# A change to a kernel

A Trainium2 kernel in raw Bass for eight cores. Each change is traced through the code before it is run; then its result is given, and at the end why.

## The inputs

The reference program's inputs, by name, type and shape, before any split over the cores:

~~~text
L0_attn_x: float32 [16, 2048, 1024]
L0_attn_W_r: float32 [1024, 1024]
L0_attn_W_k: float32 [1024, 1024]
L0_attn_W_v: float32 [1024, 1024]
L0_attn_W_w: float32 [1024, 1024]
L0_attn_W_o: float32 [1024, 1024]
L0_attn_u: float32 [16, 64]
L0_attn_tm_r: float32 [1024]
L0_attn_tm_k: float32 [1024]
L0_attn_tm_v: float32 [1024]
L0_attn_tm_w: float32 [1024]
L0_attn_ln_w: float32 [64]
L0_attn_ln_b: float32 [64]
L0_ffn_w_gate: float32 [4096, 1024]
L0_ffn_w_up: float32 [4096, 1024]
L0_ffn_w_down: float32 [1024, 4096]
~~~

## The kernel

This version passes the check below. Parts that the changes do not touch are left out, as marked.

~~~python
import contextlib
import numpy as np
import ml_dtypes
import concourse.bass as bass
import concourse.mybir as mybir
from concourse.bass_utils import run_bass_kernel_spmd
F32 = mybir.dt.float32
F16 = mybir.dt.float16
BF16 = mybir.dt.bfloat16
F8 = mybir.dt.float8e4
AF = mybir.ActivationFunctionType
ALU = mybir.AluOpType
AX = mybir.AxisListType
BQ, T, D, H, DH = 2, 2048, 1024, 16, 64
FF = 4096
NT = 16
SEQ = 8
NG = 32
EPS = 1e-5
RND = 1536.0
C4 = float(np.exp(1e-4))
MIXI = {"w": 0, "r": 1, "k": 2, "v": 3}
NCHUNK = 96
NSTG = 4
NNEG = 2
SUM_TILES = [14, 14, 14, 14, 14, 14, 12]
QNT_TILES = [12, 12, 12, 12, 12, 12, 12, 12]
Q0 = len(SUM_TILES)
LAG = 2
def build():
    nc = bass.Bass("TRN2", target_bir_lowering=False, dynamic_dma_scratch_size=2048)
    ext = lambda n, s, d=F32: nc.dram_tensor(n, s, d, kind="ExternalInput").ap()
    scr = lambda n, s, d: nc.dram_tensor(n, s, d, kind="Internal").ap()
    x_h = ext("x", [BQ * T, D])
    wf_h = {k: ext("w%st" % k, [D, D]) for k in "wrkvo"}
    wg_h, wu_h, wd_h = ext("wgt", [D, FF]), ext("wut", [D, FF]), ext("wdt", [FF, D])
    cf_h = ext("cf", [128, 306])
    cb_h = ext("cb", [128, 322], BF16)
    out_h = nc.dram_tensor("out", [BQ * T, D], F32, kind="ExternalOutput").ap()
    g8_h, u8_h, d8_h = scr("g8", [D, FF], F8), scr("u8", [D, FF], F8), scr("d8", [FF, D], F8)
    x1_h = scr("x1", [BQ * T, D], F32)
    es = contextlib.ExitStack()
    with es:
        def alloc(stack, name, shape, d):
            return stack.enter_context(nc.sbuf_tensor(name, shape, d))
        S = lambda name: es.enter_context(nc.semaphore(name))
        cf = alloc(es, "cf_s", [128, 306], F32)
        cb = alloc(es, "cb_s", [128, 322], BF16)
        wsc = alloc(es, "wsc", [128, 16], F32)
        acc = alloc(es, "acc", [128, NCHUNK], F32)
        ones, cmat, tm, up = cf[:, 0:128], cf[:, 128:258], cf[:, 258:290], cf[:, 290:298]
        lnw, lnb, eps_c, c4_c = [cf[:, 298 + i:299 + i] for i in range(4)]
        one_c = cf[:, 0:1]
        ident, bones = cb[:, 0:128], cb[:, 128:256]
        mstr, hsel = cb[:, 256:320], cb[:, 320:322]
        with contextlib.ExitStack() as ea:
            A = lambda n, s, d: alloc(ea, n, s, d)
            W = {k: A("W" + k, [128, 8, 1024], BF16) for k in "wrkvo"}
            xT = A("xT", [128, 8, 272], BF16)
            dx = A("dx", [128, 8, 256], BF16)
            mixb = [A("mix%d" % i, [128, 8, 256], BF16) for i in range(3)]
            lp = A("lp", [128, 2, 1024], F32)
            e1 = [A("e1_%d" % i, [128, 512], F32) for i in range(2)]
            e2 = [A("e2_%d" % i, [128, 8, 65], F32) for i in range(2)]
            ekb = [A("ek%d" % i, [128, 512], F32) for i in range(2)]
            xin = [A("xin%d" % i, [128, 1024], F32) for i in range(2)]
            xln = [A("xln%d" % i, [128, 1024], BF16) for i in range(2)]
            stg = [A("stg%d" % i, [128, 1024], F32) for i in range(NSTG)]
            neg = [A("neg%d" % i, [128, 1024], BF16) for i in range(NNEG)]
            q8 = [A("q8_%d" % i, [128, 1024], F8) for i in range(2)]
            rr = [A("rr%d" % i, [128, 8, 256], F32) for i in range(2)]
            rt = A("rt", [128, 8, 256], BF16)
            kt = A("kt", [128, 8, 256], BF16)
            re = [A("re%d" % i, [128, 2, 256], BF16) for i in range(2)]
            vv = A("vv", [128, 2, 1024], BF16)
            vb = A("vb", [128, 2, 1024], BF16)
            ktT = A("ktT", [128, 8, 2, 128], BF16)
            sf = [A("sf%d" % i, [128, 1024], BF16) for i in range(2)]
            st = [A("st%d" % i, [128, 512], BF16) for i in range(2)]
            st32 = A("st32", [128, 512], F32)
            osq = [A("osq%d" % i, [128, 512], BF16) for i in range(2)]
            rstd = A("rstd", [128, 512], F32)
            tt = A("tt", [128, 512], F32)
            on = A("on", [128, 8, 256], BF16)
            xr = [A("xres%d" % i, [128, 1024], F32) for i in range(2)]
            bS = A("bS", [128, 32], F32)
            hinv = A("hinv", [128, 32], F32)
            ftr = A("ftr", [128, 8, 4], F32)
            bst = A("bst", [128, 2, 12], F32)
            mv = A("mv", [128, 2, 2], F32)
            rsd = A("rsd", [128, 2], F32)
            nb = A("nb", [128, 2], F32)
            vsum = A("vsum", [128, 2, 16], F32)
        with contextlib.ExitStack() as eb:
            B = lambda n, s, d: alloc(eb, n, s, d)
            wg = B("wg_s", [128, 8, FF], F8)
            wu = B("wu_s", [128, 8, FF], F8)
            wd = B("wd_s", [128, 32, D], F8)
            x1 = [B("x1_%d" % i, [128, 1024], F32) for i in range(4)]
            hh = B("hh", [128, 1024], F32)
            hq = B("hq", [128, 1024], F16)
            hqb = B("hqb", [128, 1024], BF16)
            hqT = [B("hqT%d" % i, [128, 8, 128], BF16) for i in range(2)]
# ... lines 104 to 113 left out
            gu = [B("gu%d" % i, [128, FF], F32) for i in range(2)]
            gq = B("gq", [128, FF], F16)
            gqb = B("gqb", [128, FF], BF16)
            gqT = B("gqT", [128, 32, 128], BF16)
            sil = [B("sil%d" % i, [128, 512], F32) for i in range(2)]
        ps = es.enter_context(nc.psum_tensor("ps", [128, 4096], F32))
        def bank(b, k=1):
            return ps[:, b * 512:(b + k) * 512]
        q_c = [S("q_const%d" % i) for i in range(2)]
        q_W = {k: S("q_W" + k) for k in "wrko"}
        q_stg = [S("q_stg%d" % i) for i in range(NSTG)]
        q_xin = [S("q_xin%d" % i) for i in range(2)]
        q_T = [S("q_T%d" % i) for i in range(2)]
# ... lines 127 to 131 left out
        q_x1 = [S("q_x1_%d" % i) for i in range(4)]
        q_out = [S("q_out%d" % i) for i in range(4)]
        s_lnr, s_xln, s_w, s_l, s_re, s_rr, s_E, s_ek, s_v, s_sq, s_rstd, s_abs = [
            S("s_" + k) for k in ("lnr", "xln", "w", "l", "re", "rr", "E", "ek", "v", "sq",
                                  "rstd", "abs")]
        v_lnst, v_nb, v_col, v_mix, v_kt, v_ak, v_b, v_st, v_mask, v_t1, v_on, v_x1 = [
            S("v_" + k) for k in ("lnst", "nb", "col", "mix", "kt", "ak", "b", "st", "mask",
                                  "t1", "on", "x1")]
        v_wv, v_abs, v_acc, v_thr, v_q8 = [S("v_" + k) for k in ("wv", "abs", "acc", "thr", "q8")]
        v_vb, g_neg = S("v_vb"), S("g_neg")
        p_w, p_r, p_args, p_k, p_b, p_v, p_o, p_sc, p_kv, p_far, p_av, p_var, p_wsum = [
            S("p_" + k) for k in ("w", "r", "args", "k", "b", "v", "o", "sc", "kv", "far",
                                  "av", "var", "wsum")]
        p_of = {"w": p_w, "r": p_r, "k": p_k, "v": p_v}
        (s_ln2, s_h, s_sil) = [S("s_" + k) for k in ("ln2", "h", "sil")]
        v_st2, v_nb2, v_gu, v_out = [S("v_" + k) for k in ("st2", "nb2", "gu", "out")]
        p_gate, p_up, p_dn = [S("p_" + k) for k in ("gate", "up", "dn")]
        v_gqb, v_hqb = S("v_gqb"), S("v_hqb")
        q_gT, q_hT = S("q_gT"), S("q_hT")
        def block(h, i):
            return h[(i // 4) * 128:(i // 4 + 1) * 128, (i % 4) * 1024:(i % 4 + 1) * 1024]
        def chunk_src(i):
            j, r = i // 32, i % 32
            return rows(wd_h, r) if j == 2 else block((wg_h, wu_h)[j], r)
        def chunk_dst(i):
            j, r = i // 32, i % 32
            return rows(d8_h, r) if j == 2 else block((g8_h, u8_h)[j], r)
        def rows(h, g):
            return h[g * 128:(g + 1) * 128, :]
        def mixbuf(kind, m):
            return mixb[(4 * m + MIXI[kind]) % 3]
        def wide(w):
            return w.rearrange("(k p) o -> p k o", p=128)
        def sum_range(n):
            a = sum(SUM_TILES[:max(n, 0)])
            return range(a, a + (SUM_TILES[n] if 0 <= n < Q0 else 0))
        def qnt_count(n):
            return QNT_TILES[n - Q0] if Q0 <= n < Q0 + len(QNT_TILES) else 0
        blk = es.enter_context(nc.Block())
        @blk.sync
        def _(sy):
            for i, (dst, src) in enumerate(((cf, cf_h), (cb, cb_h))):
                sy.dma_start(out=dst[:], in_=src).then_inc(q_c[i], 16)
            def load_x(m):
                for g in range(2):
                    if m >= 1:
                        sy.wait_ge(s_xln, 2 * (m - 1) + g + 1)
                    sy.dma_start(out=xin[g][:], in_=rows(x_h, 2 * m + g)).then_inc(q_xin[g], 16)
            def turn_x(m):
                sy.wait_ge(v_col, m + 1)
                for g in range(2):
                    sy.wait_ge(s_xln, 2 * m + g + 1)
                    sy.dma_start_transpose(out=xT[:, :, 16 + 128 * g:144 + 128 * g],
                                           in_=xln[g][:]).then_inc(q_T[g], 16)
            def turn_kt(m):
                for h in range(2):
                    sy.wait_ge(v_kt, 4 * m + 2 * h + 2)
                    if m >= 1:
                        sy.wait_ge(p_kv, 4 * m)
                    sy.dma_start_transpose(
                        out=ktT[:, 4 * h:4 * h + 4, :, :].rearrange("p a b c -> p (a b) c"),
                        in_=kt[:, 4 * h:4 * h + 4, :].rearrange("p a b -> p (a b)")
                        ).then_inc(q_ktT[h], 16)
            def load_xres(n):
                for g in range(2):
                    if n >= 1:
                        sy.wait_ge(q_x1st[g], 16 * n)
                    sy.dma_start(out=xr[g][:], in_=rows(x_h, 2 * n + g)).then_inc(q_xres[g], 16)
            def store_x1(n):
                for g in range(2):
                    sy.wait_ge(v_x1, 4 * n + 2 * g + 2)
                    sy.dma_start(out=rows(x1_h, 2 * n + g), in_=xr[g][:]).then_inc(q_x1st[g], 16)
# ... lines 204 to 218 left out
            for i in range(2):
                sy.wait_ge(q_x1st[i], 16 * NT)
                sy.wait_ge(q_q8[i], 16 * (NCHUNK // 2))
            sy.wait_ge(v_on, 4 * NT)
            sy.wait_ge(p_o, 4 * NT)
# ... lines 224 to 227 left out
            def tr_h(g):
                sy.wait_ge(v_hqb, g + 1)
                if g >= 2:
                    sy.wait_ge(p_up, 8 * (g - 1))
                sy.dma_start_transpose(out=hqT[g % 2][:], in_=hqb[:]).then_inc(q_hT, 16)
            def tr_g(g):
                sy.wait_ge(v_gqb, g + 1)
                if g >= 1:
                    sy.wait_ge(p_dn, g)
                sy.dma_start_transpose(out=gqT[:], in_=gqb[:]).then_inc(q_gT, 16)
# ... lines 238 to 254 left out
            sy.wait_ge(v_out, NG)
            sy.dma_start(out=rows(out_h, NG - 1), in_=x1[(NG - 1) % 4][:]
                         ).then_inc(q_out[(NG - 1) % 4], 16)
            for i in range(4):
                sy.wait_ge(q_out[i], 16 * (NG // 4))
        @blk.gpsimd
        def _(gp):
            def stage(j, src):
                gp.dma_start(out=stg[j % NSTG][:], in_=src).then_inc(q_stg[j % NSTG], 16)
            def staged(j):
                gp.wait_ge(q_stg[j % NSTG], 16 * (j // NSTG + 1))
            def sum_free(i):
                if i < 0:
                    gp.wait_ge(v_wv, 8 + i + 1)
                elif i % 2:
                    gp.wait_ge(v_abs, i // 2 + 1)
                else:
                    gp.wait_ge(s_abs, i // 2 + 1)
            def cut(i):
                staged(8 + NCHUNK + i)
                if i >= NNEG:
                    gp.wait_ge(v_q8, i - NNEG + 1)
                gp.tensor_scalar(neg[i % NNEG][:], stg[i % NSTG][:],
                                 wsc[:, 3 + i // 32:4 + i // 32], None, ALU.is_lt
                                 ).then_inc(g_neg, 1)
            def put(i):
                gp.wait_ge(v_q8, i + 1)
                gp.dma_start(out=chunk_dst(i), in_=q8[i % 2][:]).then_inc(q_q8[i % 2], 16)
                if i + NSTG < NCHUNK:
                    stage(8 + NCHUNK + i + NSTG, chunk_src(i + NSTG))
            gp.dma_start(out=W["w"][:], in_=wide(wf_h["w"])).then_inc(q_W["w"], 16)
            gp.dma_start(out=W["r"][:], in_=wide(wf_h["r"])).then_inc(q_W["r"], 16)
            for c in range(NSTG):
                stage(c, rows(wf_h["v"], c))
            gp.dma_start(out=W["k"][:], in_=wide(wf_h["k"])).then_inc(q_W["k"], 16)
            for c in range(NSTG, 8):
                gp.wait_ge(v_wv, c - NSTG + 1)
                stage(c, rows(wf_h["v"], c))
            gp.dma_start(out=W["o"][:], in_=wide(wf_h["o"])).then_inc(q_W["o"], 16)
            for n in range(NT):
                for i in sum_range(n):
                    sum_free(i - NSTG)
                    stage(8 + i, chunk_src(i))
                if n == Q0:
                    for i in range(NSTG):
                        sum_free(NCHUNK - NSTG + i)
                        stage(8 + NCHUNK + i, chunk_src(i))
                    gp.wait_ge(v_thr, 1)
                a = sum(QNT_TILES[:max(n - Q0, 0)])
                for i in range(a, a + qnt_count(n)):
                    cut(i)
                    if i >= LAG:
                        put(i - LAG)
                if n + 1 == Q0 + len(QNT_TILES):
                    for i in range(NCHUNK - LAG, NCHUNK):
                        put(i)
        @blk.scalar
        def _(sc):
            sums = [0]
            def sum_chunk(n):
                i = sums[0]
                if i in sum_range(n):
                    sc.wait_ge(q_stg[i % NSTG], 16 * ((8 + i) // NSTG + 1))
                    sc.activation(stg[i % NSTG][:], stg[i % NSTG][:], AF.Abs,
                                  accum_out=acc[:, i:i + 1]).then_inc(s_abs, 1)
                    sums[0] += 2
            def ln_rstd(m):
                sc.wait_ge(v_lnst, m + 1)
                sc.activation(rsd[:], mv[:, :, 1], AF.Ln, bias=eps_c)
                sc.drain()
                sc.activation(rsd[:], rsd[:], AF.Exp, scale=-0.5).then_inc(s_lnr, 1)
            def ln_apply(m):
                sc.wait_ge(v_nb, m + 1)
                for g in range(2):
                    if m >= 1:
                        sc.wait_ge(q_T[g], 16 * m)
                    sc.activation(xln[g][:], xin[g][:], AF.Identity, bias=nb[:, g:g + 1],
                                  scale=rsd[:, g:g + 1]).then_inc(s_xln, 1)
            def w_evac(m, u):
                g, hf = u // 2, u % 2
                sc.wait_ge(p_w, 4 * m + u + 1)
                if u == 0 and m >= 1:
                    sc.wait_ge(p_args, 8 * m)
                sc.activation(lp[:, g, hf * 512:(hf + 1) * 512], bank(u % 2), AF.Exp, scale=-1.0
                              ).then_inc(s_w, 1)
                if hf:
                    sc.drain()
                    sc.activation(lp[:, g, :], lp[:, g, :], AF.Ln, bias=c4_c, scale=C4
                                  ).then_inc(s_l, 1)
            def r_evac(m, u):
                sc.wait_ge(p_r, 4 * m + u + 1)
                if u == 0 and m >= 2:
                    sc.wait_ge(v_on, 4 * (m - 1))
                sc.activation(rr[m % 2][:, 2 * u:2 * u + 2, :].rearrange("p a b -> p (a b)"),
                              bank(u % 2), AF.Exp, scale=-1.0).then_inc(s_re, 1)
            def r_fin(m, h):
                r = rr[m % 2][:, 4 * h:4 * h + 4, :].rearrange("p a b -> p (a b)")
                sc.drain()
                sc.activation(r, r, AF.Ln, bias=one_c)
                sc.drain()
                sc.activation(r, r, AF.Exp, scale=-1.0).then_inc(s_rr, 1)
            def decay(m, rc):
                p = rc // 2
                sc.wait_ge(p_args, 8 * m + rc + 1)
                if rc % 2 == 0 and 4 * m + p >= 2:
                    sc.wait_ge(v_ak, 4 * m + p - 1)
                a = bank(2 + rc % 2)[:, 0:260].rearrange("p (c t) -> p c t", t=65)
                h = rc % 2
                sc.activation(e1[p % 2][:, h * 256:(h + 1) * 256].rearrange("p (c t) -> p c t", t=64),
                              a[:, :, 0:64], AF.Exp)
                sc.activation(e2[p % 2][:, 4 * h:4 * h + 4, :], a, AF.Exp, scale=-1.0
                              ).then_inc(s_E, 1)
            def ek(m, p):
                sc.wait_ge(p_k, 4 * m + p + 1)
                for h in range(2):
                    sc.activation(ekb[p % 2][:, h * 256:(h + 1) * 256],
                                  bank(4 + p % 2)[:, h * 256:(h + 1) * 256], AF.Exp,
                                  bias=up[:, 2 * p + h:2 * p + h + 1]).then_inc(s_ek, 1)
            def v_evac(m, u):
                g, hf = u // 2, u % 2
                sc.wait_ge(p_v, 4 * m + u + 1)
                if u == 0 and m >= 1:
                    sc.wait_ge(p_av, 4 * m)
                    sc.wait_ge(v_vb, 2 * m)
                sc.activation(vv[:, g, hf * 512:(hf + 1) * 512], bank(u % 2), AF.Copy
                              ).then_inc(s_v, 1)
            def square(n, c):
                sc.wait_ge(p_av, 4 * n + c + 1)
                if 4 * n + c >= 2:
                    sc.wait_ge(p_var, 4 * n + c - 1)
                sc.activation(osq[c % 2][:], bank(6 + c % 2), AF.Square).then_inc(s_sq, 1)
            def rs(n, c):
                k = 4 * n + c
                sc.wait_ge(p_var, k + 1)
                if k >= 1:
                    sc.wait_ge(v_t1, k)
                sc.activation(rstd[:], bank(5), AF.Ln, bias=eps_c, scale=1.0 / DH)
                sc.drain()
                sc.activation(rstd[:], rstd[:], AF.Exp, scale=-0.5).then_inc(s_rstd, 1)
            def unit(m, i):
                if m < NT:
                    if i < 4:
                        w_evac(m, i)
                    else:
                        r_evac(m, i - 4)
                    if i == 5:
                        r_fin(m, 0)
            def part_a(n):
                for c in range(4):
                    unit(n + 1, 2 * c)
                    if c >= 1:
                        rs(n, c - 1)
                    square(n, c)
                    unit(n + 1, 2 * c + 1)
                    if c < 3:
                        sum_chunk(n)
                rs(n, 3)
            def part_b(n):
                m = n + 1
                if m < NT:
                    for p in range(4):
                        decay(m, 2 * p)
                        decay(m, 2 * p + 1)
                        if p == 0:
                            r_fin(m, 1)
                        ek(m, p)
                        sum_chunk(n)
                    for u in range(4):
                        v_evac(m, u)
                    if m + 2 < NT:
                        ln_rstd(m + 2)
                        ln_apply(m + 2)
            for i in range(2):
                sc.wait_ge(q_c[i], 16)
            ln_rstd(0)
            ln_apply(0)
            for i in range(8):
                unit(0, i)
            ln_rstd(1)
            ln_apply(1)
            part_b(-1)
            for n in range(NT):
                part_a(n)
                part_b(n)
            def ln2(g):
                sc.wait_ge(v_st2, g + 1)
                sc.activation(rs2[:, 0:1], mv2[:, 1:2], AF.Ln, bias=eps_c)
                sc.drain()
                sc.activation(rs2[:, 1:2], rs2[:, 0:1], AF.Exp, scale=-0.5).then_inc(s_ln2, 1)
            def h_apply(g):
                sc.wait_ge(v_nb2, g + 1)
                sc.activation(hh[:], x1[g % 4][:], AF.Identity, bias=nb2[:, 0:1],
                              scale=rs2[:, 1:2]).then_inc(s_h, 1)
            def silu(g, fc):
                k = 8 * g + fc
                sc.wait_ge(p_gate, k + 1)
                if k >= 2:
                    sc.wait_ge(v_gu, k - 1)
                sc.activation(sil[fc % 2][:], bank(fc % 2), AF.Silu,
                              scale=dqg[:, g % 2:g % 2 + 1]).then_inc(s_sil, 1)
            for g in range(2):
                ln2(g)
# ... lines 457 to 459 left out
            for g in range(NG):
                for fc in range(8):
                    if g + 1 < NG:
                        silu(g + 1, fc)
                    if fc == 2 and g + 2 < NG:
                        ln2(g + 2)
                    if fc == 4 and g + 2 < NG:
                        h_apply(g + 2)
        @blk.vector
        def _(v):
            qn = [0, 0]
            sums = [1]
            def sum_chunk(n):
                i = sums[0]
                if i in sum_range(n):
                    v.wait_ge(q_stg[i % NSTG], 16 * ((8 + i) // NSTG + 1))
                    v.tensor_reduce(acc[:, i:i + 1], stg[i % NSTG][:], axis=AX.X, op=ALU.add,
                                    apply_absolute_value=True).then_inc(v_abs, 1)
                    sums[0] += 2
            def q_chunk(n, last=False):
                if not last:
                    sum_chunk(n)
                    if qn[1] >= qnt_count(n):
                        return
                    qn[1] += 1
                    if n == Q0 and qn[1] <= LAG:
                        return
                i = qn[0]
                v.wait_ge(g_neg, i + 1)
                if i >= 2:
                    v.wait_ge(q_q8[i % 2], 16 * (i // 2))
                v.scalar_tensor_tensor(q8[i % 2][:], stg[i % NSTG][:], wsc[:, i // 32:i // 32 + 1],
                                       neg[i % NNEG][:], ALU.is_gt, ALU.subtract, saturate=False
                                       ).then_inc(v_q8, 1)
                qn[0] += 1
            def center_v():
                for c in range(8):
                    v.wait_ge(q_stg[c % NSTG], 16 * (c // NSTG + 1))
                    w3 = stg[c % NSTG][:].rearrange("p (h j) -> p h j", j=64)
                    v.reduce_sum(vsum[:, c % 2, :], w3, axis=AX.X)
                    v.drain()
                    v.scalar_tensor_tensor(W["v"][:, c, :].rearrange("p (h j) -> p h j", j=64),
                                           vsum[:, c % 2, :].unsqueeze(2).broadcast_to((128, 16, 64)),
                                           -1.0 / 64, w3, ALU.mult, ALU.add).then_inc(v_wv, 1)
            def w_total():
                v.wait_ge(s_abs, NCHUNK // 2)
                v.drain()
                v.reduce_sum(wsc[:, 12:15], acc[:].rearrange("p (j c) -> p j c", j=3), axis=AX.X
                             ).then_inc(v_acc, 1)
            def w_scales():
                v.wait_ge(p_wsum, 1)
                v.tensor_scalar(wsc[:, 9:12], ps[:, 7 * 512:7 * 512 + 3], 1.0 / (FF * D), 1e-5,
                                ALU.mult, ALU.max)
                v.drain()
                v.tensor_scalar(wsc[:, 0:3], wsc[:, 9:12], 0.5, None, ALU.mult)
                v.tensor_scalar(wsc[:, 3:6], wsc[:, 9:12], -0.5, None, ALU.mult)
                v.tensor_scalar(wsc[:, 6:9], wsc[:, 9:12], 1.0 / 127.0, None, ALU.mult)
                v.drain()
                v.engine_nop().then_inc(v_thr, 1)
            def ln_stats(m):
                for g in range(2):
                    v.wait_ge(q_xin[g], 16 * (m + 1))
                    for hf in range(2):
                        v.bn_stats(bst[:, g, 6 * hf:6 * hf + 6], xin[g][:, 512 * hf:512 * (hf + 1)])
                v.drain()
                v.bn_aggr(mv[:, 0, :], bst[:, 0, :])
                v.bn_aggr(mv[:, 1, :], bst[:, 1, :])
                v.drain()
                v.engine_nop().then_inc(v_lnst, 1)
            def ln_nb(m):
                v.wait_ge(s_lnr, m + 1)
                if m >= 1:
                    v.wait_ge(s_xln, 2 * m)
                v.scalar_tensor_tensor(nb[:], mv[:, :, 0], -1.0, rsd[:], ALU.mult, ALU.mult
                                       ).then_inc(v_nb, 1)
            def column(m):
                if m % SEQ == 0:
                    v.memset(xT[:, :, 15:16], 0.0).then_inc(v_col, 1)
                else:
                    v.tensor_copy(xT[:, :, 15:16], xT[:, :, 271:272]).then_inc(v_col, 1)
            def delta(m):
                for g in range(2):
                    v.wait_ge(q_T[g], 16 * (m + 1))
                v.tensor_sub(dx[:], xT[:, :, 16:272], xT[:, :, 15:271])
                v.drain()
            def mix(kind, m, a, b):
                i = MIXI[kind]
                if 4 * m + i >= 3 and a == 0:
                    pk, pn = "wrkv"[(4 * m + i - 3) % 4], (4 * m + i - 3) // 4
                    v.wait_ge(p_of[pk], 4 * (pn + 1))
                dst = mixbuf(kind, m)
                for dc in range(a, b):
                    v.scalar_tensor_tensor(dst[:, dc, :], dx[:, dc, :],
                                           tm[:, i * 8 + dc:i * 8 + dc + 1],
                                           xT[:, dc, 15:271], ALU.mult, ALU.add
                                           ).then_inc(v_mix, 1)
# ... lines 556 to 576 left out
            def factors():
                h3 = hinv[:].rearrange("p (a b) -> p a b", b=4)
                v.drain()
                v.tensor_mul(ftr[:, :, 1:4], h3[:, :, 0:3], h3[:, :, 1:4])
                v.tensor_copy(ftr[:, :, 0:1], h3[:, :, 0:1])
                v.drain()
            def b_copy(m):
                v.wait_ge(p_b, 4 * m + 4)
                if m >= 1:
                    v.wait_ge(v_vb, 2 * m)
                v.tensor_copy(bS[:], bank(6)[:, 0:32]).then_inc(v_b, 1)
            def times_b(m):
                v.wait_ge(v_b, m + 1)
                if m >= 1:
                    v.wait_ge(p_av, 4 * m)
                for g in range(2):
                    v.wait_ge(s_v, 4 * m + 2 * g + 2)
                    v.tensor_tensor(
                        vb[:, g, :].rearrange("p (h j) -> p h j", j=64),
                        vv[:, g, :].rearrange("p (h j) -> p h j", j=64),
                        bS[:, 16 * g:16 * g + 16].unsqueeze(2).broadcast_to((128, 16, 64)),
                        ALU.mult).then_inc(v_vb, 1)
            def by_head(t):
                return t.rearrange("p (a b) -> p a b", a=8)
# ... lines 601 to 619 left out
            def mask(n, g):
                v.wait_ge(p_sc, 2 * n + g + 1)
                if n >= 1:
                    v.wait_ge(p_av, 4 * (n - 1) + 2 * g + 2)
                v.tensor_mul(sf[g][:].rearrange("p (h t) -> p h t", t=64),
                             bank(2, 2).rearrange("p (h t) -> p h t", t=64),
                             mstr.unsqueeze(1).broadcast_to((128, 16, 64))).then_inc(v_mask, 1)
            def norm1(n, c):
                v.wait_ge(s_rstd, 4 * n + c + 1)
                if 4 * n + c >= 1:
                    v.wait_ge(v_on, 4 * n + c)
                v.scalar_tensor_tensor(tt[:], bank(6 + c % 2), lnw, rstd[:], ALU.mult, ALU.mult
                                       ).then_inc(v_t1, 1)
            def norm2(n, c):
                if c == 0 and n >= 1:
                    v.wait_ge(p_o, 4 * n)
                v.wait_ge(v_t1, 4 * n + c + 1)
                v.scalar_tensor_tensor(on[:, :, c * 64:(c + 1) * 64], by_head(tt[:]), lnb,
                                       rr[n % 2][:, :, c * 64:(c + 1) * 64], ALU.add, ALU.mult
                                       ).then_inc(v_on, 1)
            def o_add(n, u):
                g, hf = u // 2, u % 2
                v.wait_ge(p_o, 4 * n + u + 1)
                if hf == 0:
                    v.wait_ge(q_xres[g], 16 * (n + 1))
                cols = slice(hf * 512, (hf + 1) * 512)
                v.tensor_add(xr[g][:, cols], xr[g][:, cols], bank(u % 2)).then_inc(v_x1, 1)
            def part_a(n):
                m = n + 1
                if n == Q0:
                    w_total()
                state(n, 0)
                mask(n, 0)
                for c in range(4):
# ... lines 654 to 658 left out
                    kind, a = "kkvv"[c], 4 * (c % 2)
                    if m < NT:
                        mix(kind, m, a, a + 2)
                    if c >= 1:
                        norm2(n, c - 1)
                    if m < NT:
                        mix(kind, m, a + 2, a + 4)
                    if n == Q0 and c == 0:
                        w_scales()
                    q_chunk(n)
                if m + 1 < NT:
                    v.drain()
                    column(m + 1)
            def part_b(n):
                m = n + 1
                if m < NT:
                    ak_pair(m, 0)
                if n >= 0:
                    norm1(n, 3)
                    norm2(n, 3)
                if m < NT:
                    q_chunk(n)
                    for p in range(1, 4):
                        ak_pair(m, p)
                        q_chunk(n)
                    factors()
                    b_copy(m)
                    if m + 2 < NT:
                        ln_stats(m + 2)
                    q_chunk(n)
                    if m + 1 < NT:
                        delta(m + 1)
                        mix("w", m + 1, 0, 8)
                    if m + 2 < NT:
                        ln_nb(m + 2)
                if n >= 0:
                    for u in range(4):
                        o_add(n, u)
                        if m + 1 < NT:
                            mix("r", m + 1, 2 * u, 2 * u + 2)
                        if u < 3:
                            q_chunk(n)
                elif m + 1 < NT:
                    mix("r", m + 1, 0, 8)
                if m < NT:
                    times_b(m)
                if n + 1 == Q0 + len(QNT_TILES):
                    for i in range(LAG):
                        q_chunk(n, True)
                qn[1] = 0
            for i in range(2):
                v.wait_ge(q_c[i], 16)
            ln_stats(0)
            ln_nb(0)
            column(0)
            delta(0)
            mix("w", 0, 0, 8)
            mix("r", 0, 0, 8)
            ln_stats(1)
# ... lines 718 to 727 left out
            def stats2(g):
                v.wait_ge(q_x1[g % 4], 16 * (g // 4 + 1))
                v.bn_stats(bst2[:, 0:6], x1[g % 4][:, 0:512])
                v.bn_stats(bst2[:, 6:12], x1[g % 4][:, 512:1024])
                v.drain()
                v.bn_aggr(mv2[:], bst2[:]).then_inc(v_st2, 1)
            def nbias2(g):
                v.wait_ge(s_ln2, g + 1)
                v.scalar_tensor_tensor(nb2[:, 0:1], mv2[:, 0:1], -1.0, rs2[:, 1:2], ALU.mult,
                                       ALU.mult).then_inc(v_nb2, 1)
            def h_quant(g):
                i = g % 2
# ... lines 740 to 753 left out
                v.drain()
                v.tensor_scalar(hqb[:], hq[:], -RND, None, ALU.add).then_inc(v_hqb, 1)
            def prod(g, fc):
                k = 8 * g + fc
                v.wait_ge(p_up, k + 1)
                v.wait_ge(s_sil, k + 1)
                dst = gu[g % 2][:, fc * 512:(fc + 1) * 512]
                v.scalar_tensor_tensor(dst, bank(2 + fc % 2), dqu[:, g % 2:g % 2 + 1],
                                       sil[fc % 2][:], ALU.mult, ALU.mult).then_inc(v_gu, 1)
                v.drain()
                v.reduce_max(gmx[:, fc:fc + 1], dst, axis=AX.X, apply_absolute_value=True)
            def g_quant(g):
# ... lines 766 to 781 left out
                v.drain()
                v.tensor_scalar(gqb[:], gq[:], -RND, None, ALU.add).then_inc(v_gqb, 1)
            def final(g):
                v.wait_ge(p_dn, g + 1)
                v.scalar_tensor_tensor(x1[g % 4][:], bank(4, 2), dqd[:, g % 2:g % 2 + 1],
                                       x1[g % 4][:], ALU.mult, ALU.add).then_inc(v_out, 1)
            for g in range(2):
                stats2(g)
# ... lines 790 to 808 left out
        def _(t):
# ... lines 810 to 846 left out
            def unit(m, i):
                if m < NT:
                    if i < 4:
                        w_unit(m, i)
                    else:
                        r_unit(m, i - 4)
            def args(m, rc):
                if rc == 0:
                    t.wait_ge(s_l, 2 * (m + 1))
                if rc >= 2:
                    t.wait_ge(s_E, 8 * m + rc - 1)
                elif m >= 1:
                    t.wait_ge(v_mask, 2 * m)
                for g in range(2):
                    i = t.matmul(bank(2 + rc % 2)[:, g * 130:(g + 1) * 130],
                                 lp[:, g, rc * 128:(rc + 1) * 128], cmat, start=True, stop=True)
                i.then_inc(p_args, 1)
# ... lines 864 to 884 left out
            def b_pair(m, p):
                t.wait_ge(v_ak, 4 * m + p + 1)
                if p == 0 and m >= 1:
                    t.wait_ge(v_t1, 4 * (m - 1) + 3)
                for h in range(2):
                    for g in range(2):
                        c = 16 * g + 2 * (2 * p + h)
                        i = t.matmul(bank(6)[:, c:c + 2], re[p % 2][:, h, g * 128:(g + 1) * 128],
                                     hsel, start=True, stop=True)
                i.then_inc(p_b, 1)
# ... lines 895 to 927 left out
            def part(b, rb, h):
                return ps[rb:rb + 64, b * 512 + h * 64:b * 512 + (h + 1) * 64]
# ... lines 930 to 958 left out
            def av(n, c):
                g, rb = c // 2, 64 * (c % 2)
                tok = slice(c * 64, (c + 1) * 64)
                t.wait_ge(v_mask, 2 * n + g + 1)
                t.wait_ge(v_vb, 2 * n + g + 1)
                if c == 0:
                    t.wait_ge(v_b, n + 1)
                elif c >= 2:
                    t.wait_ge(v_t1, 4 * n + c - 1)
                elif n >= 1:
                    t.wait_ge(v_t1, 4 * n)
                if n == Q0 and c == 1:
                    t.wait_ge(v_thr, 1)
                far = 64 - rb
                def carried(hp, rc):
                    return t.matmul(part(6 + c % 2, hp, rc),
                                    st[c % 2][hp:hp + 64, rc * 64:rc * 64 + 64],
                                    rt[hp:hp + 64, rc, tok], start=(rc == 0), stop=False,
                                    tile_position=(hp, hp))
                def within(hp, rc):
                    h = slice((2 * rc + hp // 64) * 64, (2 * rc + hp // 64 + 1) * 64)
                    t.matmul(part(6 + c % 2, hp, rc), vv[rb:rb + 64, g, h],
                             sf[g][rb:rb + 64, hp * 8 + rc * 64:hp * 8 + rc * 64 + 64],
                             start=False, stop=False, tile_position=(rb, hp))
                    return t.matmul(part(6 + c % 2, hp, rc), vb[rb:rb + 64, g, h],
                                    ident[rb:rb + 64, rb:rb + 64], start=False, stop=(rc == 7),
                                    tile_position=(rb, hp))
                for rc in range(8):
# ... lines 987 to 990 left out
                    within(rb, rc)
                t.wait_ge(p_far, 4 * n + c + 1)
                for rc in range(8):
                    i = within(far, rc)
                i.then_inc(p_av, 1)
            def var(n, c):
                t.wait_ge(s_sq, 4 * n + c + 1)
                if c >= 1:
                    t.wait_ge(s_rstd, 4 * n + c)
                t.matmul(bank(5), bones, osq[c % 2][:], start=True, stop=True).then_inc(p_var, 1)
            def w_sums():
                t.wait_ge(v_acc, 1)
                t.wait_ge(v_t1, 4 * Q0)
                t.matmul(ps[:, 7 * 512:7 * 512 + 3], ones, wsc[:, 12:15], start=True, stop=True
                         ).then_inc(p_wsum, 1)
            def part_a(n):
                front(n, 0)
                for c in range(4):
                    kv(n, c)
                    if n == Q0 and c == 0:
                        w_sums()
                    unit(n + 1, 2 * c)
# ... lines 1013 to 1019 left out
            def part_b(n):
                m = n + 1
                if m < NT:
                    args(m, 0)
                    args(m, 1)
                    for p in range(4):
                        k_pair(m, p)
                        if p < 3:
                            args(m, 2 * p + 2)
                            args(m, 2 * p + 3)
                        if p >= 1:
                            b_pair(m, p - 1)
                    v_unit(m, 0)
                    b_pair(m, 3)
                    for u in range(1, 4):
                        v_unit(m, u)
                if n >= 0:
                    for u in range(4):
                        o_unit(n, u)
# ... lines 1039 to 1044 left out
            def gate_up(g, fc):
                k = 8 * g + fc
                if fc == 0:
                    t.wait_ge(q_hT, 16 * (g + 1))
                if k >= 2:
                    t.wait_ge(v_gu, k - 1)
                for b, w, done in ((fc % 2, wg, p_gate), (2 + fc % 2, wu, p_up)):
                    for kc in range(8):
                        i = t.matmul(bank(b), hqT[g % 2][:, kc, :],
                                     w[:, kc, fc * 512:(fc + 1) * 512],
                                     start=(kc == 0), stop=(kc == 7))
                    i.then_inc(done, 1)
            def down(g):
                t.wait_ge(q_gT, 16 * (g + 1))
                if g >= 1:
                    t.wait_ge(v_out, g)
                for hf in range(2):
                    for kc in range(32):
                        i = t.matmul(bank(4 + hf), gqT[:, kc, :],
                                     wd[:, kc, hf * 512:(hf + 1) * 512],
                                     start=(kc == 0), stop=(kc == 31))
                i.then_inc(p_dn, 1)
# ... lines 1067 to 1072 left out
            for g in range(NG):
# ... lines 1074 to 1076 left out
                down(g)
    return nc
def _prep_inputs(ip):
    f = lambda k: np.asarray(ip[k], np.float32)
    x = f("L0_attn_x")
    cf = np.zeros((128, 306), np.float32)
    cf[:, 0:128] = 1.0
    s = np.arange(128)[:, None]
    for j in range(2):
        t = np.arange(65)[None, :]
        cf[:, 128 + 65 * j:193 + 65 * j] = (s // 64 == j) * np.where(s % 64 >= t, 0.5, -0.5)
    for m, k in enumerate(["tm_w", "tm_r", "tm_k", "tm_v"]):
        cf[:, 258 + 8 * m:266 + 8 * m] = f("L0_attn_" + k).reshape(8, 128).T
    cf[:, 290:298] = f("L0_attn_u").reshape(8, 128).T
    cf[:, 298] = np.tile(f("L0_attn_ln_w"), 2)
    cf[:, 299] = np.tile(f("L0_attn_ln_b"), 2)
    cf[:, 300], cf[:, 301] = EPS, C4
    cb = np.zeros((128, 322), np.float32)
    cb[:, 0:128] = np.eye(128)
    cb[:, 128:256] = s // 64 == np.arange(128)[None, :] // 64
    cb[:, 256:320] = np.arange(64)[None, :] > s % 64
    cb[:, 320:322] = s // 64 == np.arange(2)[None, :]
    tr = lambda k: np.ascontiguousarray(f(k).T)
    base = {
        "wwt": tr("L0_attn_W_w"), "wrt": tr("L0_attn_W_r"), "wkt": tr("L0_attn_W_k"),
        "wvt": tr("L0_attn_W_v"), "wot": tr("L0_attn_W_o"),
        "wgt": tr("L0_ffn_w_gate"), "wut": tr("L0_ffn_w_up"), "wdt": tr("L0_ffn_w_down"),
        "cf": cf, "cb": cb.astype(ml_dtypes.bfloat16),
    }
    return [dict(base, x=np.ascontiguousarray(x[2 * c:2 * c + 2]).reshape(BQ * T, D))
            for c in range(8)]
def kernel(**inputs):
    in_maps = _prep_inputs(inputs)
    nc = build()
    res = run_bass_kernel_spmd(nc, in_maps, core_ids=list(range(8)))
    return np.concatenate([r["out"].reshape(BQ, T, D) for r in res.results], axis=0
                          ).astype(np.float32)
~~~

## The check

Each version is built for the chip and then run in the instruction-level simulator with its race detector on. The run must end, and the outputs must be finite and agree with the reference within bounds. A version can fail by a data race, a semaphore race, a deadlock, NaN or inf, wrong values, a read of memory that it has not written, or a refusal by the build. The simulator fills memory that was never written with NaN and refuses most reads of bytes that still belong to an earlier tile. The race detector takes semaphore waits and drains, with what follows from them, as order. Queue order serves between TensorE's matmuls and transposes, except in the row-tile case below; on another engine it does not order a compute instruction's write after an earlier compute instruction's read, whatever the distance. It also counts as data races, when nothing orders them, two engines on one PSUM bank and 32-partition quadrant, reads included; two matmuls from different row tiles of one tiling mode into one bank and quadrant; and two Pool instructions in which different Q7 cores both read or both write the same 16 partitions, the cores being counted from each operand's start partition. A wait on an engine's compute instruction covers its earlier compute instructions. Most reads of SBUF or PSUM bytes last written under another tensor's name are refused, padding included.

## Change 1, to the kernel above

~~~diff
--- before.py
+++ after.py
@@ -22,7 +22,7 @@
 MIXI = {"w": 0, "r": 1, "k": 2, "v": 3}
 NCHUNK = 96
 NSTG = 4
-NNEG = 2
+NRND = 3
 SUM_TILES = [14, 14, 14, 14, 14, 14, 12]
 QNT_TILES = [12, 12, 12, 12, 12, 12, 12, 12]
 Q0 = len(SUM_TILES)
@@ -47,10 +47,9 @@
         cf = alloc(es, "cf_s", [128, 306], F32)
         cb = alloc(es, "cb_s", [128, 322], BF16)
         wsc = alloc(es, "wsc", [128, 16], F32)
-        acc = alloc(es, "acc", [128, NCHUNK], F32)
         ones, cmat, tm, up = cf[:, 0:128], cf[:, 128:258], cf[:, 258:290], cf[:, 290:298]
         lnw, lnb, eps_c, c4_c = [cf[:, 298 + i:299 + i] for i in range(4)]
-        one_c = cf[:, 0:1]
+        one_c, rnd_c = cf[:, 0:1], cf[:, 302:303]
         ident, bones = cb[:, 0:128], cb[:, 128:256]
         mstr, hsel = cb[:, 256:320], cb[:, 320:322]
         with contextlib.ExitStack() as ea:
@@ -66,7 +65,7 @@
             xin = [A("xin%d" % i, [128, 1024], F32) for i in range(2)]
             xln = [A("xln%d" % i, [128, 1024], BF16) for i in range(2)]
             stg = [A("stg%d" % i, [128, 1024], F32) for i in range(NSTG)]
-            neg = [A("neg%d" % i, [128, 1024], BF16) for i in range(NNEG)]
+            rw = [A("rw%d" % i, [128, 1024], F16) for i in range(NRND)]
             q8 = [A("q8_%d" % i, [128, 1024], F8) for i in range(2)]
             rr = [A("rr%d" % i, [128, 8, 256], F32) for i in range(2)]
             rt = A("rt", [128, 8, 256], BF16)
@@ -78,7 +77,7 @@
             sf = [A("sf%d" % i, [128, 1024], BF16) for i in range(2)]
             st = [A("st%d" % i, [128, 512], BF16) for i in range(2)]
             st32 = A("st32", [128, 512], F32)
-            osq = [A("osq%d" % i, [128, 512], BF16) for i in range(2)]
+            osq = A("osq", [128, 512], BF16)
             rstd = A("rstd", [128, 512], F32)
             tt = A("tt", [128, 512], F32)
             on = A("on", [128, 8, 256], BF16)
@@ -90,7 +89,8 @@
             mv = A("mv", [128, 2, 2], F32)
             rsd = A("rsd", [128, 2], F32)
             nb = A("nb", [128, 2], F32)
-            vsum = A("vsum", [128, 2, 16], F32)
+            acc = q8[0][:].bitcast(F32)
+            vsum = q8[1][:].bitcast(F32)[:, 0:32].rearrange("p (a h) -> p a h", a=2)
         with contextlib.ExitStack() as eb:
             B = lambda n, s, d: alloc(eb, n, s, d)
             wg = B("wg_s", [128, 8, FF], F8)
@@ -138,7 +138,7 @@
             S("v_" + k) for k in ("lnst", "nb", "col", "mix", "kt", "ak", "b", "st", "mask",
                                   "t1", "on", "x1")]
         v_wv, v_abs, v_acc, v_thr, v_q8 = [S("v_" + k) for k in ("wv", "abs", "acc", "thr", "q8")]
-        v_vb, g_neg = S("v_vb"), S("g_neg")
+        v_vb, v_rw, s_rw = [S(k) for k in ("v_vb", "v_rw", "s_rw")]
         p_w, p_r, p_args, p_k, p_b, p_v, p_o, p_sc, p_kv, p_far, p_av, p_var, p_wsum = [
             S("p_" + k) for k in ("w", "r", "args", "k", "b", "v", "o", "sc", "kv", "far",
                                   "av", "var", "wsum")]
@@ -261,8 +261,6 @@
         def _(gp):
             def stage(j, src):
                 gp.dma_start(out=stg[j % NSTG][:], in_=src).then_inc(q_stg[j % NSTG], 16)
-            def staged(j):
-                gp.wait_ge(q_stg[j % NSTG], 16 * (j // NSTG + 1))
             def sum_free(i):
                 if i < 0:
                     gp.wait_ge(v_wv, 8 + i + 1)
@@ -270,18 +268,13 @@
                     gp.wait_ge(v_abs, i // 2 + 1)
                 else:
                     gp.wait_ge(s_abs, i // 2 + 1)
-            def cut(i):
-                staged(8 + NCHUNK + i)
-                if i >= NNEG:
-                    gp.wait_ge(v_q8, i - NNEG + 1)
-                gp.tensor_scalar(neg[i % NNEG][:], stg[i % NSTG][:],
-                                 wsc[:, 3 + i // 32:4 + i // 32], None, ALU.is_lt
-                                 ).then_inc(g_neg, 1)
+            def refill(i):
+                if i + NSTG < NCHUNK:
+                    gp.wait_ge(s_rw, i + 1)
+                    stage(8 + NCHUNK + i + NSTG, chunk_src(i + NSTG))
             def put(i):
                 gp.wait_ge(v_q8, i + 1)
                 gp.dma_start(out=chunk_dst(i), in_=q8[i % 2][:]).then_inc(q_q8[i % 2], 16)
-                if i + NSTG < NCHUNK:
-                    stage(8 + NCHUNK + i + NSTG, chunk_src(i + NSTG))
             gp.dma_start(out=W["w"][:], in_=wide(wf_h["w"])).then_inc(q_W["w"], 16)
             gp.dma_start(out=W["r"][:], in_=wide(wf_h["r"])).then_inc(q_W["r"], 16)
             for c in range(NSTG):
@@ -299,10 +292,9 @@
                     for i in range(NSTG):
                         sum_free(NCHUNK - NSTG + i)
                         stage(8 + NCHUNK + i, chunk_src(i))
-                    gp.wait_ge(v_thr, 1)
                 a = sum(QNT_TILES[:max(n - Q0, 0)])
                 for i in range(a, a + qnt_count(n)):
-                    cut(i)
+                    refill(i)
                     if i >= LAG:
                         put(i - LAG)
                 if n + 1 == Q0 + len(QNT_TILES):
@@ -310,7 +302,7 @@
                         put(i)
         @blk.scalar
         def _(sc):
-            sums = [0]
+            sums, qn = [0], [0, 0]
             def sum_chunk(n):
                 i = sums[0]
                 if i in sum_range(n):
@@ -318,6 +310,19 @@
                     sc.activation(stg[i % NSTG][:], stg[i % NSTG][:], AF.Abs,
                                   accum_out=acc[:, i:i + 1]).then_inc(s_abs, 1)
                     sums[0] += 2
+            def q_chunk(n):
+                if qn[1] >= qnt_count(n):
+                    return
+                i = qn[0]
+                if i == 0:
+                    sc.wait_ge(v_thr, 1)
+                sc.wait_ge(q_stg[i % NSTG], 16 * ((8 + NCHUNK + i) // NSTG + 1))
+                if i >= NRND:
+                    sc.wait_ge(v_q8, i - NRND + 1)
+                sc.activation(rw[i % NRND][:], stg[i % NSTG][:], AF.Identity, bias=rnd_c,
+                              scale=wsc[:, i // 32:i // 32 + 1]).then_inc(s_rw, 1)
+                qn[0] += 1
+                qn[1] += 1
             def ln_rstd(m):
                 sc.wait_ge(v_lnst, m + 1)
                 sc.activation(rsd[:], mv[:, :, 1], AF.Ln, bias=eps_c)
@@ -380,9 +385,9 @@
                               ).then_inc(s_v, 1)
             def square(n, c):
                 sc.wait_ge(p_av, 4 * n + c + 1)
-                if 4 * n + c >= 2:
-                    sc.wait_ge(p_var, 4 * n + c - 1)
-                sc.activation(osq[c % 2][:], bank(6 + c % 2), AF.Square).then_inc(s_sq, 1)
+                if 4 * n + c >= 1:
+                    sc.wait_ge(p_var, 4 * n + c)
+                sc.activation(osq[:], bank(6 + c % 2), AF.Square).then_inc(s_sq, 1)
             def rs(n, c):
                 k = 4 * n + c
                 sc.wait_ge(p_var, k + 1)
@@ -408,6 +413,7 @@
                     unit(n + 1, 2 * c + 1)
                     if c < 3:
                         sum_chunk(n)
+                    q_chunk(n)
                 rs(n, 3)
             def part_b(n):
                 m = n + 1
@@ -419,11 +425,14 @@
                             r_fin(m, 1)
                         ek(m, p)
                         sum_chunk(n)
+                        q_chunk(n)
                     for u in range(4):
                         v_evac(m, u)
+                        q_chunk(n)
                     if m + 2 < NT:
                         ln_rstd(m + 2)
                         ln_apply(m + 2)
+                qn[1] = 0
             for i in range(2):
                 sc.wait_ge(q_c[i], 16)
             ln_rstd(0)
@@ -485,13 +494,19 @@
                     if n == Q0 and qn[1] <= LAG:
                         return
                 i = qn[0]
-                v.wait_ge(g_neg, i + 1)
+                v.wait_ge(s_rw, i + 1)
+                v.tensor_scalar(rw[i % NRND][:], rw[i % NRND][:], -RND, 1.0, ALU.add, ALU.min
+                                ).then_inc(v_rw, 1)
+                if i >= 1:
+                    q_end(i - 1)
+                qn[0] += 1
+            def q_end(i):
+                v.wait_ge(v_rw, i + 1)
                 if i >= 2:
                     v.wait_ge(q_q8[i % 2], 16 * (i // 2))
-                v.scalar_tensor_tensor(q8[i % 2][:], stg[i % NSTG][:], wsc[:, i // 32:i // 32 + 1],
-                                       neg[i % NNEG][:], ALU.is_gt, ALU.subtract, saturate=False
-                                       ).then_inc(v_q8, 1)
-                qn[0] += 1
+                v.tensor_scalar(q8[i % 2][:], rw[i % NRND][:], -1.0, None, ALU.max,
+                                saturate=False
+                                ).then_inc(v_q8, 1)
             def center_v():
                 for c in range(8):
                     v.wait_ge(q_stg[c % NSTG], 16 * (c // NSTG + 1))
@@ -504,15 +519,14 @@
             def w_total():
                 v.wait_ge(s_abs, NCHUNK // 2)
                 v.drain()
-                v.reduce_sum(wsc[:, 12:15], acc[:].rearrange("p (j c) -> p j c", j=3), axis=AX.X
+                v.reduce_sum(wsc[:, 12:15], acc[:, 0:NCHUNK].rearrange("p (j c) -> p j c", j=3), axis=AX.X
                              ).then_inc(v_acc, 1)
             def w_scales():
                 v.wait_ge(p_wsum, 1)
                 v.tensor_scalar(wsc[:, 9:12], ps[:, 7 * 512:7 * 512 + 3], 1.0 / (FF * D), 1e-5,
                                 ALU.mult, ALU.max)
                 v.drain()
-                v.tensor_scalar(wsc[:, 0:3], wsc[:, 9:12], 0.5, None, ALU.mult)
-                v.tensor_scalar(wsc[:, 3:6], wsc[:, 9:12], -0.5, None, ALU.mult)
+                v.reciprocal(wsc[:, 0:3], wsc[:, 9:12])
                 v.tensor_scalar(wsc[:, 6:9], wsc[:, 9:12], 1.0 / 127.0, None, ALU.mult)
                 v.drain()
                 v.engine_nop().then_inc(v_thr, 1)
@@ -705,6 +719,7 @@
                 if n + 1 == Q0 + len(QNT_TILES):
                     for i in range(LAG):
                         q_chunk(n, True)
+                    q_end(NCHUNK - 1)
                 qn[1] = 0
             for i in range(2):
                 v.wait_ge(q_c[i], 16)
@@ -997,7 +1012,7 @@
                 t.wait_ge(s_sq, 4 * n + c + 1)
                 if c >= 1:
                     t.wait_ge(s_rstd, 4 * n + c)
-                t.matmul(bank(5), bones, osq[c % 2][:], start=True, stop=True).then_inc(p_var, 1)
+                t.matmul(bank(5), bones, osq[:], start=True, stop=True).then_inc(p_var, 1)
             def w_sums():
                 t.wait_ge(v_acc, 1)
                 t.wait_ge(v_t1, 4 * Q0)
@@ -1090,7 +1105,7 @@
     cf[:, 290:298] = f("L0_attn_u").reshape(8, 128).T
     cf[:, 298] = np.tile(f("L0_attn_ln_w"), 2)
     cf[:, 299] = np.tile(f("L0_attn_ln_b"), 2)
-    cf[:, 300], cf[:, 301] = EPS, C4
+    cf[:, 300], cf[:, 301], cf[:, 302], cf[:, 303] = EPS, C4, RND, -RND
     cb = np.zeros((128, 322), np.float32)
     cb[:, 0:128] = np.eye(128)
     cb[:, 128:256] = s // 64 == np.arange(128)[None, :] // 64
~~~

### Trace

1. Hunks in order.
   - `NNEG` becomes `NRND = 3`.
   - The `acc` tensor (384 bytes) goes; `rnd_c` names cf column 302.
   - `neg` (2 x 2048 bytes) becomes `rw` (3 x 2048, F16).
   - `osq` shrinks to one buffer.
   - `acc` and `vsum` become F32 views of `q8[0]` and `q8[1]`.
   - `g_neg` goes; `v_rw` and `s_rw` come.
   - On gpsimd, `staged` and `cut` go with their waits on q_stg, v_q8 and v_thr; `refill` waits `s_rw`.
   - On scalar, `q_chunk` is new: four calls in part_a, eight in part_b.
   - `square` waits for one var earlier.
   - On vector, `q_chunk` rounds in place and calls `q_end(i - 1)`; a closing `q_end(95)` is added.
   - `w_scales` writes a reciprocal to wsc[:, 0:3].
   - cf columns 302 and 303 are filled on the host.

2. Does phase A still fit? Growth is 2048 - 384 - 1024 - 128 = 512 bytes. In bytes per partition:
   - cf, cb and wsc: 1932. W: 81920, giving 83852.
   - xT, dx, mixb: 20736, giving 104588.
   - lp, e1, e2, ekb: 8192 + 4096 + 4160 + 4096, giving 125132.
   - xin, xln, stg: 28672, giving 153804.
   - rw, q8, rr: 6144 + 2048 + 16384, giving 178380.
   - rt, kt, re, vv, vb, ktT, sf: 26624, giving 205004.
   - st, st32, osq, rstd, tt: 9216, giving 214220.
   - on, xr: 12288, giving 226508. The small tensors add 512: 227020.

   The Trainium skill's SBUF page gives 224 KiB active, 229376 bytes. Less `dynamic_dma_scratch_size=2048` that leaves about 227,170, so about 150 bytes remain. Rounding the odd sizes up to 32 bytes costs about 120 of them.

3. Are the aliased bytes ordered? A q8 buffer is 1024 bytes, or 256 F32, so 96 `acc` columns fit. `w_total` waits s_abs 48 and drains before reading acc. Its read ends before `v_acc`, which leads through `w_sums` and `p_wsum` to `w_scales`, ahead of `q_end(0)`. `vsum` slot c%2 is rewritten two trips later, with the `v.drain()` of trip c + 1 between. The tensor name stays that of the q8 buffer throughout, and `q_end` writes a full F8 row before each `put` reads it.

4. Single `osq`: `square(n, c)` waits p_var 4n + c. The preceding `rs(n, c - 1)` already waited for that same value, and for c = 0 `rs(n - 1, 3)` did. The new wait adds no cycle, and `var` still waits s_sq.

5. Staging slots. `refill(i)` waits s_rw i + 1, then stages j = 108 + i into slot i % 4, whose only reader was scalar chunk i. Scalar waits q_stg at 16 * ((104 + i) // 4 + 1): 432 for i = 0, which is the 27th load of slot 0. The first four loads follow `sum_free(92..95)`. Without its v_thr wait gpsimd merely stages earlier, since scalar takes that wait itself at i == 0.

6. Arithmetic. F16 near 1536 has unit spacing, so `Identity` with scale 1/mean and bias 1536 rounds to an integer. Subtracting 1536, then min 1 and max -1, gives the ternary value. `rnd_c` is loaded under q_c[0], which scalar awaits. wsc[:, 0:3] is written before the drain that precedes v_thr. Columns 3:6 have no printed reader left. Legality: F16 and F8 SBUF operands on ScalarE and VectorE, no PSUM involved.

7. Data order on `rw`. Vector chunk i waits s_rw i + 1, and `q_end(i)` waits v_rw i + 1. Scalar overwrites slot i % 3 only after v_q8 reaches i - 2, when `q_end(i - 3)` is done. No unordered access shows. This ring wait is, however, a new dependence of scalar on vector, so call positions must be compared.

8. Count the slots for n = 7, which is Q0, so m = 8.
   - Scalar makes calls 0 to 3 in part_a, 4 to 7 after `ek(m, p)`, and 8 to 11 after `v_evac(m, u)`. Call t handles chunk t.
   - Vector makes calls 0 to 3 in part_a, 4 after `norm2(n, 3)`, 5 to 7 after `ak_pair(m, 1..3)`, 8 after `ln_stats(m + 2)`, and 9 to 11 in the `o_add` loop.
   - Vector calls 0 and 1 return at `qn[1] <= LAG`, so call t handles chunk t - 2 and then `q_end(t - 3)`.

   Scalar call t therefore needs `q_end(t - 3)`, which is exactly vector call t. The ring has no slack: each scalar call from 3 on requires the vector call of the same number.

9. Can vector reach each call before scalar passes its own?
   - Call 3: scalar waits v_q8 1. Vector call 3 needs norm work on c = 2; `rs(n, 2)` comes before scalar's `square(n, 3)`. It can proceed on the printed lines; 654 to 658 are left out.
   - Call 4: vector needs `norm1(n, 3)`, hence `rs(n, 3)`, and `ak_pair(m, 0)`. The printed scalar producers precede scalar call 4. ak_pair itself is left out.
   - Calls 5 to 7: the decays and `ek(m, p)` precede scalar's call in the same trip.
   - Call 8: vector needs p_b 4m + 4, from `b_pair(3)` behind `v_unit(m, 0)`, which requires no later scalar quantization. `ln_stats(10)` needs x loaded; the sync ordering lines are left out.

10. Call 9. Scalar, after `v_evac(8, 1)`, handles chunk 9 and executes `sc.wait_ge(v_q8, i - NRND + 1)`, which is v_q8 >= 7. Vector after call 8 has handled chunks 0 to 6 and ends 0 to 5, so v_q8 is 6. The seventh increment is `q_end(6)`, in call 9 with chunk 7, inside the `o_add` loop.

    Before that loop vector runs `delta(9)`, `mix("w", 9, 0, 8)` and `if m + 2 < NT: ln_nb(m + 2)`. That last is `ln_nb(10)`, since 10 < 16. It begins `v.wait_ge(s_lnr, m + 1)`, here s_lnr >= 11.

11. Who brings s_lnr to 11? Scalar calls `ln_rstd(0)`, `ln_rstd(1)`, then one per part_b(n) for m + 2 = n + 3. `part_b(-1)` through `part_b(6)` give indices 2 to 9, so s_lnr is 10. The eleventh is `ln_rstd(10)` in `part_b(7)`, placed after the whole `for u in range(4)` loop, hence after scalar calls 8 to 11.

    Scalar call 9 waits for vector call 9; vector waits at `ln_nb(10)` for scalar's `ln_rstd(10)`, queued behind call 9. Could another instruction raise either semaphore? `s_lnr` is incremented only in `ln_rstd`, `v_q8` only in `q_end`. The circle closes, whatever the timing.

12. Is call 9 possibly skipped? Scalar's `qn[1]` is 9, below `qnt_count(7)` = 12, and `i >= NRND` holds. Vector adds no chunk elsewhere before the loop: the q_chunk calls of its part_b are printed in full, and those in part_a could exceed four only through the five omitted lines. Scalar's part_a and part_b are printed whole. The old version had no such edge, because gpsimd, not scalar, waited on v_q8 there.

13. Weighing. Space is tight but adds up; aliases, staging and rounding hold on the printed lines. The certain fault is the mutual wait in `part_b(7)`: scalar on v_q8 7, vector on s_lnr 11. It stops the run before any output is compared, and no race was found ahead of it. The forecast is a deadlock.

Verdict before the run: it deadlocks (chance of passing: 4 in 100).

### Result

The version deadlocked.

~~~text
DeadlockException: Deadlock detected!
simulate(): machine quiescent with 5 timeline(s) still parked — deadlock:
  Core 0: DVE waits for ACT, ACT waits for DVE.
  Core 0: DVE is stuck at I-6114 (EventSemaphore, just before kernel.py:547): s_lnr (Sem133) is 10 and must be >= 11. ACT I-2522 (Activation, kernel.py:330) would add 1, but comes 15 instructions after I-2507, where ACT is stuck; 5 more instructions would add to it.
  Core 0: ACT is stuck at I-2507 (EventSemaphore, just before kernel.py:322): v_q8 (Sem161) is 6 and must be >= 7. DVE I-6127 (TensorScalarPtr, kernel.py:507) would add 1, but comes 13 instructions after I-6114, where DVE is stuck; 89 more instructions would add to it.
  Core 0: SP is stuck at I-250 (EventSemaphore, just before kernel.py:203): v_x1 (Sem156) is 28 and must be >= 30. DVE I-6119 (TensorTensor, kernel.py:660) would add 1, but comes 5 instructions after I-6114, where DVE is stuck; 35 more instructions would add to it.
  Core 0: PE is stuck at I-15691 (EventSemaphore, just before kernel.py:939): s_v (Sem141) is 34 and must be >= 35. ACT I-2510 (Activation, kernel.py:384) would add 1, but comes 3 instructions after I-2507, where ACT is stuck; 29 more instructions would add to it.
  Core 0: PL is stuck at I-984 (EventSemaphore, just before kernel.py:277): v_q8 (Sem161) is 6 and must be >= 7. DVE I-6127 (TensorScalarPtr, kernel.py:507) would add 1, but comes 13 instructions after I-6114, where DVE is stuck; 89 more instructions would add to it.
~~~

## Trying a fix

Steps 10 and 11 found it: ACT, at v_q8 6, needs 7 from call 9's `q_end(6)`; DVE, at s_lnr 10, needs 11 from `ln_rstd(10)`. Moving only `ln_rstd` would leave PE's s_v 35 behind ACT's call 9, so the four calls must follow both the evacuations and `ln_apply`.

~~~diff
--- before.py
+++ after.py
@@ -429,8 +429,9 @@
                     for u in range(4):
                         v_evac(m, u)
-                        q_chunk(n)
                     if m + 2 < NT:
                         ln_rstd(m + 2)
                         ln_apply(m + 2)
+                    for u in range(4):
+                        q_chunk(n)
                 qn[1] = 0
             for i in range(2):
~~~

Vector call 8 needs only chunk 6, so it can reach `ln_nb` before scalar's moved calls; the four evacuations also let PE reach `o_unit`. Vector calls 9 to 11 can then free the ring. Chunk order, counts and space stay the same. The remaining risks are calls 0 to 2 from n = 8 on, which the failed run never reached and where left-out lines count, and rounding near one half. A pass is more likely than not. Chance of passing: 82 in 100.

The patched version passed the check.

The run confirms that all groups finish and the values agree; it was not run on a chip. The patch cures the fault, giving up the interleaving of four roundings with the V evacuations. "the four calls must follow both the evacuations and `ln_apply`" is too strong: call 8 got past its wait after `v_evac(8, 0)`, and `ln_nb(10)` needs `ln_rstd(10)`, not `ln_apply(10)`. The message shows PE waiting for s_v 35, but that this wait stands before `o_unit` rests on left-out lines. No hunk was tested alone.

## Why change 1 failed

The rule, from code and message: an in-order queue stops at its unmet wait, so nothing queued behind that wait can help to meet it. In the original kernel the wait in `ln_nb` stood too, but gpsimd's `cut`, not scalar, waited on `v_q8`. A chip would hang too: the Trainium skill's hang page lists unsatisfiable semaphore waits as a cause.

The trace in hindsight. The forecast was right. Steps 8, 10 and 11 decided it.

One wording is reversed: step 1 says "`square` waits for one var earlier", but the count rises from 4n + c - 1 to 4n + c, one var later; step 4 uses the right value. Step 5's "merely stages earlier" is also wrong about the dropped `v_thr` wait: the first four loads stood ahead of that wait already, and `refill(0)` waits for `s_rw` 1, which comes after scalar's own `v_thr` wait. Step 1 counts that wait among those of `staged` and `cut`, but it stood in gpsimd's loop over n. Step 1 also says that vector's `q_chunk` rounds; scalar's F16 write rounds, as step 6 has it, and vector subtracts 1536 and takes the minimum.

Steps 9 and 12 leaned partly on left-out lines of ak_pair, part_a and the sync queue; the stop at chunk 9 settles both for group 7. The failed run ends there. The patched version passed, so with it the later groups ran as well, and its outputs, the rounding included, agreed with the reference within bounds.

To carry over. When work on one in-order engine gains a ring wait on another engine, number both engines' calls per group, lag included, and check that no wait the consumer meets before freeing a slot depends on something the producer issues after its own ring wait.
